# A change to a kernel

A Trainium2 kernel in raw Bass. Each change is traced through the code before it is run; then its result is given, and at the end why.

## The inputs

The reference program's inputs, by name, type and shape:

~~~text
r_dense_features: float32 [2048, 128]
ids: int32 [2048, 26]
tbl_0: float32 [12500, 128]
tbl_1: float32 [125000, 128]
tbl_2: float32 [1000, 128]
tbl_3: float32 [12500, 128]
tbl_4: float32 [1000, 128]
tbl_5: float32 [12500, 128]
tbl_6: float32 [1000, 128]
tbl_7: float32 [1000, 128]
tbl_8: float32 [1000, 128]
tbl_9: float32 [1250, 128]
tbl_10: float32 [1000, 128]
tbl_11: float32 [1250, 128]
tbl_12: float32 [12500, 128]
tbl_13: float32 [1250, 128]
tbl_14: float32 [1000, 128]
tbl_15: float32 [12500, 128]
tbl_16: float32 [1000, 128]
tbl_17: float32 [1250, 128]
tbl_18: float32 [1000, 128]
tbl_19: float32 [12500, 128]
tbl_20: float32 [12500, 128]
tbl_21: float32 [1000, 128]
tbl_22: float32 [12500, 128]
tbl_23: float32 [12500, 128]
tbl_24: float32 [1000, 128]
tbl_25: float32 [1000, 128]
W_top1: float32 [607, 512]
b_top1: float32 [512]
W_top2: float32 [512, 256]
b_top2: float32 [256]
W_top3: float32 [256, 1]
~~~

## The kernel

This version passes the check below. Lines that stand in the diff are not repeated here, as marked.

~~~python
from contextlib import ExitStack
import numpy as np
import concourse.bass as bass
from concourse import mybir
ALU = mybir.AluOpType
ACT = mybir.ActivationFunctionType
F32 = mybir.dt.float32
F32R = mybir.dt.float32r
I32 = mybir.dt.int32
P = 128
FEATURES = 26
VECTORS = FEATURES + 1
SLOT = 32
QUAD = P // SLOT
TWICE = 3
SECOND = VECTORS
GROUPS = P // SLOT
JJ = (VECTORS - TWICE) // GROUPS
MOVING = VECTORS - 1
SUBS = 2
TILE = SUBS * P
BATCHES = 4
BQ = P // QUAD // BATCHES
UPPER1, UPPER2 = 512, 256
M1, M2 = UPPER1 // P, UPPER2 // P
LOOKED_UP = [2, 4, 6, 7, 8, 10]
GATHERED = [f for f in range(FEATURES) if f not in LOOKED_UP]
ORDER = LOOKED_UP + GATHERED + [FEATURES]
NL, NG = len(LOOKED_UP), len(GATHERED)
CHUNKS = 8
HALVES = 2
# ... lines 32 to 41 stand in the diff
def gathered_block(u, g):
    return LB + u * GB + g
def looked_up_block(l):
    return l // 2
def ends_block(l):
    return l % 2 == 1 or l == NL - 1
LAST_OF_ROWS = [gathered_block(u, GB - 1) for u in range(SUBS)]
def bank_of(block):
    return block % 2
def blocks_in(bank, blocks=BLOCKS):
# ... lines 52 to 65 stand in the diff
            return ctx.enter_context(nc.sbuf_tensor(name, shape, dt))
        def psum(name, shape):
            return ctx.enter_context(nc.psum_tensor(name, shape, F32))
        def sem(name):
            return ctx.enter_context(nc.semaphore(name))
        w1_hi = sb("w1_hi", [P, JJ, UPPER1], F32R)
        w1_lo = sb("w1_lo", [P, JJ, UPPER1], F32R)
        wd_raw = sb("wd_raw", [P, 2, UPPER1], F32)
        w2_raw = sb("w2_raw", [P, M1, UPPER2], F32)
        wd_sum = sb("wd_sum", [P, UPPER1], F32)
        wd_hi = sb("wd_hi", [P, UPPER1], F32R)
        wd_lo = sb("wd_lo", [P, UPPER1], F32R)
# ... lines 78 to 83 stand in the diff
        rown_sb = sb("rown_sb", [P, CHUNKS], F32)
        table_hi = sb("table_hi", [P, NL, CHUNKS, P], F32R)
        table_lo = sb("table_lo", [P, NL, CHUNKS, P], F32R)
# ... lines 87 to 107 stand in the diff
        in_vectors = [stage[:, i * one:(i + 1) * one] for i in range(2)]
        in_rows = [rows[1][:].rearrange("p v d -> p (v d)")[:, i * one:(i + 1) * one] for i in range(2)]
        in_work = [work[:, i * one:(i + 1) * one] for i in range(NL - 4)]
        table_raw = [x.rearrange("p (c d) -> p c d", c=CHUNKS) for x in in_vectors + in_rows + in_work]
        ps_v = [psum(f"ps_v{b}", [P, 512]) for b in range(2)]
        ps_g = [psum(f"ps_g{b}", [P, BQ, P]) for b in range(2)]
        ps_h = [psum(f"ps_h{b}", [P, 512]) for b in range(2)]
        rown_in = sem("rown_in")
        eye_in = sem("eye_in")
        table_in = [sem(f"table_in{l}") for l in range(NL)]
        small_weights_in = sem("small_weights_in")
        w1_in = sem("w1_in")
        rounded = sem("rounded")
        summed = sem("summed")
        table_split = sem("table_split")
        work_free = sem("work_free")
        weights_split = sem("weights_split")
# ... lines 125 to 131 stand in the diff
        spread_in = sem("spread_in")
        onehot_made = sem("onehot_made")
        onehot_used = sem("onehot_used")
        turned = [sem(f"turned{b}") for b in range(2)]
        vectors_out = [sem(f"vectors_out{b}") for b in range(2)]
        x_hi_out = sem("x_hi_out")
        x_split = sem("x_split")
        products = [sem(f"products{b}") for b in range(2)]
        act_moved = sem("act_moved")
        dve_moved = sem("dve_moved")
        act_group0 = sem("act_group0")
        dve_group0 = sem("dve_group0")
        pairs_hi_out = sem("pairs_hi_out")
        pairs_split = sem("pairs_split")
# ... lines 146 to 165 stand in the diff
                           + ((ahead + 1) * blocks_in(bank, STEPS) + FREE))
                sp.dma_start(samples(out, n, ahead).rearrange("b o -> o b"), y).then_inc(stored, 16)
                sp.wait_ge(stored, n * 16 + (ahead + 1) * 16)
                sp.sem_inc(y_sent, 1)
            sp.sem_inc(y_sent, FREE)
            load_idx(0, 0, 0)
            load_spread(0, 0)
            sp.dma_start(rown_sb[:], row_numbers).then_inc(rown_in, 16)
            for l in range(NL):
                sp.dma_start(table_raw[l], small_tables[:, l]).then_inc(table_in[l], 16)
                if l == 1:
                    load_idx(0, 0, 1)
                    sp.dma_start(eye_sb[:], eye).then_inc(eye_in, 16)
# ... lines 179 to 209 stand in the diff
            store(0, tiles - 1)
        @block.gpsimd
        def _(pool):
            with pool.Fori(0, tiles) as t:
                for u in range(SUBS):
                    pool.wait_ge(idx_in[u], t * 16 + 16)
                    pool.wait_ge(rows_used[u], t + FREE)
                    pool.sem_inc(gathering, 1)
                    for n, f in enumerate(GATHERED):
                        nc.gpsimd.indirect_dma_start(
                            rows[u][:, n, :], None, tables[f],
                            bass.IndirectOffsetOnAxis(ap=idx[u][:, f:f + 1], axis=0),
                        ).then_inc(rows_in[u][n // 4], 16)
        @block.tensor
        def _(pe):
            def bank_free(t, b):
                pe.wait_ge(vectors_out[bank_of(b)], bank_uses(t, b) + FREE)
            def look_up(t, l):
                b = looked_up_block(l)
                if l % 2 == 0:
                    bank_free(t, b)
                to = ps_v[bank_of(b)][:, (l % 2) * TILE:(l % 2 + 1) * TILE]
                for c in range(CHUNKS):
                    if c % HC == 0:
                        pe.wait_ge(onehot_made, t * (NL * HALVES) + (l * HALVES + c // HC + 1))
                    nc.tensor.matmul(to, table_hi[:, l, c, :], onehot[:, l % RING, c, :], start=c == 0, stop=False)
                    last = nc.tensor.matmul(to, table_lo[:, l, c, :], onehot[:, l % RING, c, :],
# ... lines 237 to 255 stand in the diff
            def multiply_pairs(t, u, k):
                before = t * (SUBS * BATCHES) + (u * BATCHES + k - 1 + BANKS)
                pe.wait_ge(act_moved, before)
                pe.wait_ge(dve_moved, before)
                for q in range(BQ):
                    s = u * P + (k * BQ + q) * QUAD
                    last = nc.tensor.matmul(
                        ps_g[k % 2][:, q, 0:QUAD * MOVING],
                        vectors[:, s:s + QUAD, :].rearrange("p s v -> p (s v)"),
                        vectors[:, s:s + QUAD, VECTORS - MOVING:VECTORS], start=True, stop=True)
                last.then_inc(products[k % 2], 1)
            def step_free(t, step):
                pe.wait_ge(layer_read[step % 2], t * blocks_in(step % 2, STEPS) + (step // 2 + FREE))
            def three(step, w_hi, w_lo, a_hi, a_lo, first=False, last=False):
                to = ps_h[step % 2][:, 0:TILE]
                nc.tensor.matmul(to, w_hi, a_hi, start=first, stop=False)
                nc.tensor.matmul(to, w_lo, a_hi, start=False, stop=False)
# ... lines 273 to 280 stand in the diff
                    pe.wait_ge(pairs_split, t * (SUBS * 2) + SUBS * 2)
                for k in range(JJ):
                    last = three(m, w1_hi[:, k, c], w1_lo[:, k, c], pairs_hi[:, k, :], pairs_lo[:, k, :],
                                 last=k == JJ - 1)
                last.then_inc(layer[m % 2], 1)
            def layer2(t, m):
                step_free(t, M1 + m)
                c = slice(m * P, m * P + P)
                for k in range(M1):
                    if m == 0:
                        pe.wait_ge(r1_split, t * M1 + (k + 1))
                    last = three(M1 + m, w2_hi[:, k, c], w2_lo[:, k, c], r1_hi[:, k, :], r1_lo[:, k, :],
# ... lines 293 to 336 stand in the diff
                layer2(tiles - 1, m)
            layer3(tiles - 1)
        def block_places(b):
            bank = ps_v[bank_of(b)]
            if b < LB:
                n = min(2, NL - 2 * b)
# ... lines 343 to 349 stand in the diff
            n = min(TWICE - 2 * b, 2)
            if n > 0:
                return (ps_v[bank_of(b)][:, 0:n * TILE].rearrange("p (v s) -> p v s", v=n),
                        vectors[:, :, SECOND + 2 * b:SECOND + 2 * b + n].rearrange("p s v -> p v s"))
        def column(s, j):
            return s * MOVING + j - (VECTORS - MOVING)
        def samples_of(k, s):
            first = k * BQ * QUAD + s
            return slice(first, first + (BQ - 1) * QUAD + 1, QUAD)
        def share(u, k, s, g):
            frm = ps_g[k % 2][SLOT * s:SLOT * s + SLOT, :, column(s, TWICE + g):column(s + 1, 1):GROUPS]
            return pairs[u][SLOT * g:SLOT * g + SLOT, :, samples_of(k, s)], frm.rearrange("p q j -> p j q")
        def share_of_first(u, k, s):
            frm = ps_g[k % 2][SLOT * s:SLOT * s + TWICE, :, column(s, 1):column(s, TWICE)]
            return pairs[u][0:TWICE, 0:TWICE - 1, samples_of(k, s)], frm.rearrange("p q j -> p j q")
        @block.scalar
        def _(act):
            def block_out(t, b):
                if bank_of(b) == 0:
                    act.wait_ge(turned[0], bank_uses(t, b) + 1)
                    if b in LAST_OF_ROWS:
                        act.sem_inc(rows_used[LAST_OF_ROWS.index(b)], 1)
                    if second_place(b):
                        frm, to = second_place(b)
# ... lines 374 to 384 stand in the diff
                    for s in ACT_SAMPLES:
                        last = nc.scalar.copy(*share(u, k, s, g))
                    if g == 0:
                        last.then_inc(act_group0, 1)
                act.wait_ge(act_group0, t * (SUBS * BATCHES) + (u * BATCHES + k + 1))
                for s in ACT_SAMPLES:
                    last = nc.scalar.copy(*share_of_first(u, k, s))
                last.then_inc(act_moved, 1)
            def round_pairs(t, u, h):
                moved = u * BATCHES + (h + 1) * BATCHES // 2 + BANKS
                act.wait_ge(act_moved, t * (SUBS * BATCHES) + moved)
                act.wait_ge(dve_moved, t * (SUBS * BATCHES) + moved)
                a, b = h * P // 2, (h + 1) * P // 2
                nc.scalar.copy(pairs_hi[:, :, u * P + a:u * P + b], pairs[u][:, :, a:b]).then_inc(pairs_hi_out, 1)
            def layer_out(t, step):
                bank = step % 2
                act.wait_ge(layer[bank], t * blocks_in(bank, STEPS) + (step // 2 + 1))
                frm = ps_h[bank][:, 0:TILE]
                if step < M1:
                    bias = b1_sb[:, step:step + 1]
                    nc.scalar.activation(r1[:, step, :], frm, ACT.Relu, bias=bias)
                    last = nc.scalar.activation(r1_hi[:, step, :], frm, ACT.Relu, bias=bias)
                elif step < M1 + M2:
                    m = step - M1
                    last = nc.scalar.activation(r2[:, m, :], frm, ACT.Relu, bias=b2_sb[:, m:m + 1])
                else:
# ... lines 411 to 416 stand in the diff
            for bank in range(2):
                act.sem_inc(layer_read[bank], FREE)
            act.dma_start(w3_sb[:], w3).then_inc(small_weights_in, 16)
            act.dma_start(b1_sb[:], b1).then_inc(small_weights_in, 16)
            act.dma_start(b2_sb[:], b2).then_inc(small_weights_in, 16)
            for l in range(NL):
                act.wait_ge(table_in[l], 16)
                nc.scalar.copy(table_hi[:, l], table_raw[l]).then_inc(rounded, 1)
                if l == 1:
                    act.wait_ge(table_split, 2)
                if l == NL - 1:
                    block_out(0, looked_up_block(0))
            act.wait_ge(small_weights_in, 16 * 5)
            nc.scalar.copy(w2_hi[:], w2_raw[:]).then_inc(rounded, 1)
# ... lines 431 to 475 stand in the diff
        def _(dve):
            def half_used(t, l, h):
                if ends_block(l) and h == HALVES - 1:
                    b = looked_up_block(l)
                    dve.wait_ge(turned[bank_of(b)], bank_uses(t, b) + 1)
                else:
                    dve.wait_ge(onehot_used, t * (NL * HALVES - LB) + (l * HALVES - l // 2 + h + 1))
            def make_onehot(t, l, halves=range(HALVES), first=False):
                for h in halves:
                    if l >= RING:
                        half_used(t, l - RING, h)
                    elif not first:
                        half_used(t - 1, max(i for i in range(NL) if i % RING == l), h)
                    for c in range(h * HC, (h + 1) * HC):
                        last = nc.vector.tensor_scalar(onehot[:, l % RING, c, :], spread[:, l, :], rown_sb[:, c:c + 1],
                                                       None, ALU.is_equal)
                    last.then_inc(onehot_made, 1)
            def block_out(t, b):
                if bank_of(b) == 1:
                    dve.wait_ge(turned[1], bank_uses(t, b) + 1)
                    if b in LAST_OF_ROWS:
                        dve.sem_inc(rows_used[LAST_OF_ROWS.index(b)], 1)
                    if second_place(b):
                        frm, to = second_place(b)
# ... lines 500 to 509 stand in the diff
                    for s in DVE_SAMPLES:
                        last = nc.vector.tensor_copy(*share(u, k, s, g))
                    if g == 0:
                        last.then_inc(dve_group0, 1)
                dve.wait_ge(dve_group0, t * (SUBS * BATCHES) + (u * BATCHES + k + 1))
                for s in DVE_SAMPLES:
                    last = nc.vector.tensor_copy(*share_of_first(u, k, s))
                last.then_inc(dve_moved, 1)
            def split_pairs(t, u, h):
                dve.wait_ge(pairs_hi_out, t * (SUBS * 2) + (u * 2 + h + 1))
                a, b = h * P // 2, (h + 1) * P // 2
                nc.vector.tensor_tensor(pairs_lo[:, :, u * P + a:u * P + b], pairs[u][:, :, a:b],
                                        pairs_hi[:, :, u * P + a:u * P + b].bitcast(F32), ALU.subtract
                                        ).then_inc(pairs_split, 1)
            def split_r1(t, m):
# ... lines 525 to 530 stand in the diff
                dve.wait_ge(rounded, done)
                nc.vector.tensor_tensor(table_lo[:, l], table_raw[l], table_hi[:, l].bitcast(F32),
                                        ALU.subtract).then_inc(table_split, 1)
            dve.wait_ge(rown_in, 16)
            dve.wait_ge(spread_in, 16)
            make_onehot(0, 0, first=True)
            split_table(0, 1)
            split_table(1, 2)
            make_onehot(0, 1, first=True)
            split_table(2, 3)
            make_onehot(0, 2)
            split_table(3, 4)
            dve.wait_ge(table_split, 4)
            dve.sem_inc(rows_used[1], FREE)
            make_onehot(0, 3)
            split_table(4, 5)
            make_onehot(0, 4)
            split_table(5, 6)
            dve.wait_ge(table_split, 6)
# ... lines 550 to 605 stand in the diff
    for i in range(FEATURES):
        row[i, FEATURES] = P + i
        for j in range(i + 1, FEATURES):
            row[i, j] = at
            at += 1
    def row_of(i, j):
        return row[min(ORDER[i], ORDER[j]), max(ORDER[i], ORDER[j])]
    where = np.full((JJ, GROUPS, SLOT), -1)
    for j in range(TWICE, VECTORS):
        for i in range(j):
            where[(j - TWICE) // GROUPS, (j - TWICE) % GROUPS, i if i >= TWICE else SECOND + i] = row_of(i, j)
    for j in range(1, TWICE):
        for i in range(j):
            where[j - 1, 0, i] = row_of(i, j)
    return where.reshape(JJ, P)
def kernel(**inputs):
    import concourse.bacc as bacc
    from concourse.bass_utils import run_bass_kernel_spmd
    a = {k: np.asarray(v) for k, v in inputs.items()}
    where = pair_rows()
    w1 = a["W_top1"]
    w1_pairs = np.zeros((JJ, P, UPPER1), w1.dtype)
    w1_pairs[where >= 0] = w1[where[where >= 0]]
    small = np.zeros((NL, CHUNKS * P, P), np.float32)
    for l, f in enumerate(LOOKED_UP):
        small[l, :len(a[f"tbl_{f}"])] = a[f"tbl_{f}"]
# ... lines 632 to 638 stand in the diff
        "b1": np.ascontiguousarray(a["b_top1"].reshape(M1, P).T),
        "w2": a["W_top2"],
        "b2": np.ascontiguousarray(a["b_top2"].reshape(M2, P).T),
        "w3": np.ascontiguousarray(a["W_top3"].reshape(M2, P).T),
        "eye": np.eye(P, dtype=np.float32),
        "row_numbers": np.arange(CHUNKS * P, dtype=np.float32).reshape(CHUNKS, P).T.copy(),
    }
    for f in GATHERED:
        data[f"tbl_{f}"] = a[f"tbl_{f}"]
    nc = bacc.Bacc("TRN2", target_bir_lowering=False, num_devices=1)
    d = {k: nc.dram_tensor(f"in_{k}", v.shape, mybir.dt.from_np(v.dtype), kind="ExternalInput").ap()
         for k, v in data.items()}
    out = nc.dram_tensor("out_y", (a["ids"].shape[0], 1), F32, kind="ExternalOutput").ap()
    build_dlrm_tower(nc, d["ids"], d["looked_ids"], d["dense"], {f: d[f"tbl_{f}"] for f in GATHERED}, d["small_tables"],
                     d["w1_pairs"], d["w1_dense"], d["b1"], d["w2"], d["b2"], d["w3"], d["eye"],
                     d["row_numbers"], out)
    r = run_bass_kernel_spmd(nc, [{f"in_{k}": v for k, v in data.items()}], core_ids=[0])
    return r.results[0]["out_y"]
~~~

## The check

Each version is built for the chip and then run in the instruction-level simulator with its race detector on. The run must end, and the outputs must be finite and agree with the reference within bounds. A version can fail by a data race, a semaphore race, a deadlock, NaN or inf, wrong values, a read of memory that it has not written, or a refusal by the build. The simulator fills memory that was never written with NaN and refuses most reads of bytes that still belong to an earlier tile.

## Change 1, to the kernel above

~~~diff
--- before.py
+++ after.py
@@ -32,10 +32,11 @@
 HC = CHUNKS // HALVES
 RING = 2
 LB = -(-NL // 2)
-GB = -(-(NG + 1) // 4)
+GB = -(-NG // 4)
 BLOCKS = LB + SUBS * GB
-TURNED_AFTER_STEP = [[0, 1], [2, 3], [4, 5]]
-TURNED_AFTER_BATCH = [[0, 1], [2, 3], [4, 5], []]
+TURNED_AFTER_LOOKUP = {4: [(0, 0)], 5: [(0, 2)]}
+TURNED_AFTER_STEP = {0: [(0, 1), (0, 4)], 1: [(0, 3), (1, 1)]}
+TURNED_AFTER_BATCH = [[(1, 0)], [(1, 2), (1, 3)], [(1, 4)], []]
 ACT_SAMPLES, DVE_SAMPLES = (0, 1, 2), (3,)
 FREE = 1
 BANKS = 2
@@ -52,14 +53,12 @@
     return (blocks - bank + 1) // 2
 def bank_uses(t, block):
     return t * blocks_in(bank_of(block)) + blocks_in(bank_of(block), block)
-def gathered_vectors(g):
-    return range(4 * g, min(4 * g + 4, NG + 1))
 def gathers(g):
-    return min(4 * g + 4, NG) - 4 * g
+    return range(4 * g, min(4 * g + 4, NG))
 STEPS = M1 + M2 + 1
 def build_dlrm_tower(nc, ids, looked_ids, dense, tables, small_tables, w1_pairs, w1_dense, b1, w2, b2, w3, eye,
                      row_numbers, out):
-    tiles = dense.shape[0] // TILE
+    tiles = ids.shape[0] // TILE
     ctx = ExitStack()
     with ctx:
         def sb(name, shape, dt):
@@ -78,6 +77,7 @@
         w2_hi = sb("w2_hi", [P, M1, UPPER2], F32R)
         w2_lo = sb("w2_lo", [P, M1, UPPER2], F32R)
         w3_sb = sb("w3_sb", [P, M2], F32)
+        ones = sb("ones", [P, 1], F32)
         b1_sb = sb("b1_sb", [P, M1], F32)
         b2_sb = sb("b2_sb", [P, M2], F32)
         eye_sb = sb("eye_sb", [P, P], F32)
@@ -87,21 +87,23 @@
         idx = [sb(f"idx{u}", [P, FEATURES], I32) for u in range(SUBS)]
         spread = sb("spread", [P, NL, TILE], I32)
         onehot = sb("onehot", [P, RING, CHUNKS, TILE], F32R)
-        rows = [sb(f"rows{u}", [P, NG + 1, P], F32) for u in range(SUBS)]
+        rows = [sb(f"rows{u}", [P, NG, P], F32) for u in range(SUBS)]
         vectors = sb("vectors", [P, TILE, SLOT], F32)
+        x = sb("x", [P, TILE], F32)
         x_hi = sb("x_hi", [P, TILE], F32R)
         x_lo = sb("x_lo", [P, TILE], F32R)
         pairs_hi = sb("pairs_hi", [P, JJ, TILE], F32R)
         pairs_lo = sb("pairs_lo", [P, JJ, TILE], F32R)
         r1_hi = sb("r1_hi", [P, M1, TILE], F32R)
         r1_lo = sb("r1_lo", [P, M1, TILE], F32R)
-        work = sb("work", [P, SUBS * JJ * P + (M1 + M2 + 1) * TILE], F32)
+        work = sb("work", [P, SUBS * JJ * P + (M1 + M2 + 3) * TILE], F32)
         at = SUBS * JJ * P
         pairs = [work[:, u * JJ * P:(u + 1) * JJ * P].rearrange("p (k s) -> p k s", k=JJ)
                  for u in range(SUBS)]
         r1 = work[:, at:at + M1 * TILE].rearrange("p (m s) -> p m s", m=M1)
         r2 = work[:, at + M1 * TILE:at + (M1 + M2) * TILE].rearrange("p (m s) -> p m s", m=M2)
-        y = work[0:1, at + (M1 + M2) * TILE:at + (M1 + M2 + 1) * TILE]
+        weighted = work[:, at + (M1 + M2) * TILE:at + (M1 + M2 + 2) * TILE].rearrange("p (m s) -> p m s", m=2)
+        y = work[0:1, at + (M1 + M2 + 2) * TILE:at + (M1 + M2 + 3) * TILE]
         w1_raw = work[:, 0:JJ * UPPER1].rearrange("p (k n) -> p k n", k=JJ)
         stage = vectors[:].rearrange("p s v -> p (s v)")
         one = CHUNKS * P
@@ -125,7 +127,7 @@
         w1_split = sem("w1_split")
         pads_zeroed = sem("pads_zeroed")
         idx_in = [sem(f"idx_in{u}") for u in range(SUBS)]
-        dense_in = [sem(f"dense_in{u}") for u in range(SUBS)]
+        dense_in = sem("dense_in")
         rows_in = [[sem(f"rows_in{u}_{g}") for g in range(GB)] for u in range(SUBS)]
         rows_used = [sem(f"rows_used{u}") for u in range(SUBS)]
         gathering = sem("gathering")
@@ -146,20 +148,21 @@
         layer = [sem(f"layer{b}") for b in range(2)]
         layer_read = [sem(f"layer_read{b}") for b in range(2)]
         r1_split = sem("r1_split")
+        r2_weighted = sem("r2_weighted")
         stored = sem("stored")
         y_sent = sem("y_sent")
         block = ctx.enter_context(nc.Block())
         @block.sync
         def _(sp):
-            def samples(x, n, ahead, u=0, count=TILE):
-                return x[ahead * TILE + u * P:, :][bass.ds(n * TILE, count), :]
+            def samples(a, n, ahead, u=0, count=TILE):
+                return a[ahead * TILE + u * P:, :][bass.ds(n * TILE, count), :]
             def load_spread(n, ahead):
                 sp.dma_start(spread[:], looked_ids[:, ahead * TILE:][:, bass.ds(n * TILE, TILE)]
                              .partition_broadcast(P)).then_inc(spread_in, 16)
             def load_idx(n, ahead, u):
                 sp.dma_start(idx[u][:], samples(ids, n, ahead, u, P)).then_inc(idx_in[u], 16)
-            def load_dense(n, ahead, u):
-                sp.dma_start(rows[u][:, NG, :], samples(dense, n, ahead, u, P)).then_inc(dense_in[u], 16)
+            def load_dense(n, ahead):
+                sp.dma_start(x[:], dense[:, ahead * TILE:][:, bass.ds(n * TILE, TILE)]).then_inc(dense_in, 16)
             def store(n, ahead):
                 bank = (STEPS - 1) % 2
                 sp.wait_ge(layer_read[bank], n * blocks_in(bank, STEPS)
@@ -179,31 +182,33 @@
                 if l == 3:
                     sp.dma_start(wd_raw[:], w1_dense).then_inc(small_weights_in, 16)
                     sp.dma_start(w2_raw[:], w2.rearrange("(k p) n -> p k n", p=P)).then_inc(small_weights_in, 16)
-            load_dense(0, 0, 0)
-            sp.wait_ge(rows_used[1], FREE)
-            load_dense(0, 0, 1)
+            load_dense(0, 0)
             sp.wait_ge(work_free, 1)
             sp.dma_start(w1_raw, w1_pairs).then_inc(w1_in, 16)
             def load_next(n, ahead, u):
                 for g in range(GB):
-                    if gathers(g):
-                        sp.wait_ge(rows_in[u][g], n * (16 * gathers(g)) + ahead * (16 * gathers(g)))
+                    each = 16 * len(gathers(g))
+                    sp.wait_ge(rows_in[u][g], n * each + ahead * each)
                 load_idx(n, ahead, u)
-                sp.wait_ge(rows_used[u], n + (ahead + FREE))
-                load_dense(n, ahead, u)
+            def load_next_dense(n, ahead):
+                sp.wait_ge(x_split, n + ahead)
+                load_dense(n, ahead)
             def load_next_spread(n, ahead):
                 sp.wait_ge(onehot_made, n * (NL * HALVES) + ahead * (NL * HALVES))
                 load_spread(n, ahead)
             load_next(0, 1, 0)
             load_next_spread(0, 1)
+            load_next_dense(0, 1)
             load_next(0, 1, 1)
             load_next(0, 2, 0)
             load_next_spread(0, 2)
+            load_next_dense(0, 2)
             store(0, 0)
             load_next(0, 2, 1)
             with sp.Fori(0, tiles - 3) as t:
                 load_next(t, 3, 0)
                 load_next_spread(t, 3)
+                load_next_dense(t, 3)
                 store(t, 1)
                 load_next(t, 3, 1)
             store(0, tiles - 2)
@@ -237,19 +242,18 @@
                                             start=False, stop=c == CHUNKS - 1)
                     if c % HC == HC - 1:
                         last.then_inc(turned[bank_of(b)] if ends_block(l) and c == CHUNKS - 1 else onehot_used, 1)
-            def turn(t, u, some):
-                for g in some:
-                    if gathers(g):
-                        pe.wait_ge(rows_in[u][g], t * (16 * gathers(g)) + 16 * gathers(g))
-                    if g == GB - 1:
-                        pe.wait_ge(dense_in[u], t * 16 + 16)
+            def turn(t, some):
+                for u, g in some:
                     b = gathered_block(u, g)
+                    each = 16 * len(gathers(g))
+                    pe.wait_ge(rows_in[u][g], t * each + each)
                     bank_free(t, b)
-                    for n, v in enumerate(gathered_vectors(g)):
+                    for n, v in enumerate(gathers(g)):
                         last = nc.tensor.transpose(ps_v[bank_of(b)][:, n * P:(n + 1) * P],
                                                    rows[u][:, v, :], eye_sb[:])
                     last.then_inc(turned[bank_of(b)], 1)
             def vectors_ready(t, u):
+                pe.wait_ge(x_split, t + 1)
                 ready = gathered_block(u + 1, 0)
                 for bank in range(2):
                     pe.wait_ge(vectors_out[bank], t * blocks_in(bank) + (blocks_in(bank, ready) + FREE))
@@ -273,8 +277,6 @@
                 return nc.tensor.matmul(to, w_hi, a_lo, start=False, stop=last)
             def layer1(t, m):
                 step_free(t, m)
-                if m == 0:
-                    pe.wait_ge(x_split, t * SUBS + SUBS)
                 c = slice(m * P, m * P + P)
                 three(m, wd_hi[:, c], wd_lo[:, c], x_hi[:], x_lo[:], first=True)
                 if m == 0:
@@ -293,44 +295,44 @@
                                  first=k == 0, last=k == M1 - 1)
                 last.then_inc(layer[(M1 + m) % 2], 1)
             def layer3(t):
-                bank = (M1 + M2) % 2
                 step_free(t, M1 + M2)
-                for m in range(M2):
-                    step = M1 + m
-                    pe.wait_ge(layer_read[step % 2], t * blocks_in(step % 2, STEPS) + (step // 2 + 1 + FREE))
-                    last = nc.tensor.matmul(ps_h[bank][0:1, 0:TILE], w3_sb[:, m:m + 1], r2[:, m, :],
-                                            start=m == 0, stop=m == M2 - 1)
-                last.then_inc(layer[bank], 1)
+                pe.wait_ge(r2_weighted, t * M2 + M2)
+                nc.tensor.matmul(ps_h[(M1 + M2) % 2][0:1, 0:TILE], ones[:], weighted[:, M2 - 1, :],
+                                 start=True, stop=True).then_inc(layer[(M1 + M2) % 2], 1)
+            def multiply_first(t):
+                vectors_ready(t, 0)
+                for k in range(BATCHES):
+                    multiply_pairs(t, 0, k)
+                    turn(t, TURNED_AFTER_BATCH[k])
+            def multiply_second(t):
+                vectors_ready(t, 1)
+                for k in range(BATCHES):
+                    multiply_pairs(t, 1, k)
             for l in range(NL):
                 pe.wait_ge(table_split, l + 1)
                 look_up(0, l)
             pe.wait_ge(eye_in, 16)
-            turn(0, 0, range(GB))
+            for l in range(NL):
+                turn(0, TURNED_AFTER_LOOKUP.get(l, []))
+            for m in range(M2):
+                turn(0, TURNED_AFTER_STEP[m])
             pe.wait_ge(pads_zeroed, 1)
-            vectors_ready(0, 0)
-            for k in range(BATCHES):
-                multiply_pairs(0, 0, k)
-            turn(0, 1, range(GB))
-            pe.wait_ge(weights_split, 1)
+            multiply_first(0)
             with pe.Fori(0, tiles - 1) as t:
-                vectors_ready(t, 1)
-                for k in range(BATCHES):
-                    multiply_pairs(t, 1, k)
+                multiply_second(t)
+                pe.wait_ge(weights_split, 1)
                 look_up(t + 1, 0)
                 look_up(t + 1, 1)
                 for m in range(M1):
                     layer1(t, m)
                     look_up(t + 1, 2 + m)
-                for n in range(3):
-                    turn(t + 1, 0, TURNED_AFTER_STEP[n])
-                    layer2(t, n) if n < M2 else layer3(t)
-                vectors_ready(t + 1, 0)
-                for k in range(BATCHES):
-                    multiply_pairs(t + 1, 0, k)
-                    turn(t + 1, 1, TURNED_AFTER_BATCH[k])
-            vectors_ready(tiles - 1, 1)
-            for k in range(BATCHES):
-                multiply_pairs(tiles - 1, 1, k)
+                    turn(t + 1, TURNED_AFTER_LOOKUP.get(2 + m, []))
+                for m in range(M2):
+                    layer2(t, m)
+                    turn(t + 1, TURNED_AFTER_STEP[m])
+                layer3(t)
+                multiply_first(t + 1)
+            multiply_second(tiles - 1)
             for m in range(M1):
                 layer1(tiles - 1, m)
             for m in range(M2):
@@ -343,7 +345,7 @@
                 return (bank[:, 0:n * TILE].rearrange("p (v s) -> p v s", v=n),
                         vectors[:, :, 2 * b:2 * b + n].rearrange("p s v -> p v s"))
             u, g = divmod(b - LB, GB)
-            n, first = len(gathered_vectors(g)), NL + 4 * g
+            n, first = len(gathers(g)), NL + 4 * g
             return (bank[:, 0:n * P].rearrange("p (v s) -> p v s", v=n),
                     vectors[:, u * P:(u + 1) * P, first:first + n].rearrange("p s v -> p v s"))
         def second_place(b):
@@ -374,11 +376,9 @@
                         nc.scalar.copy(to, frm)
                     frm, to = block_places(b)
                     nc.scalar.copy(to, frm).then_inc(vectors_out[0], 1)
-            def dense_out(t, u):
-                b = gathered_block(u, GB - 1)
-                act.wait_ge(vectors_out[bank_of(b)], bank_uses(t, b) + (1 + FREE))
-                nc.scalar.copy(x_hi[:, u * P:(u + 1) * P], vectors[:, u * P:(u + 1) * P, VECTORS - 1]
-                               ).then_inc(x_hi_out, 1)
+            def dense_out(t):
+                act.wait_ge(dense_in, t * 16 + 16)
+                nc.scalar.copy(x_hi[:], x[:]).then_inc(x_hi_out, 1)
             def move(t, u, k):
                 act.wait_ge(products[k % 2], t * (SUBS * 2) + (u * 2 + k // 2 + 1))
                 for g in range(GROUPS):
@@ -411,6 +411,18 @@
                     act.wait_ge(y_sent, t + FREE)
                     last = nc.scalar.copy(y, ps_h[bank][0:1, 0:TILE])
                 last.then_inc(layer_read[bank], 1)
+            def first_products_out(t):
+                for k in range(BATCHES):
+                    move(t, 0, k)
+                    if k % 2:
+                        round_pairs(t, 0, k // 2)
+                    for u, g in TURNED_AFTER_BATCH[k]:
+                        block_out(t, gathered_block(u, g))
+            def second_products_out(t):
+                for k in range(BATCHES):
+                    move(t, 1, k)
+                    if k % 2:
+                        round_pairs(t, 1, k // 2)
             act.sem_inc(rows_used[0], FREE)
             act.sem_inc(vectors_out[0], FREE)
             act.sem_inc(act_moved, BANKS)
@@ -431,45 +443,32 @@
             block_out(0, looked_up_block(4))
             act.wait_ge(w1_in, 16)
             nc.scalar.copy(w1_hi[:], w1_raw).then_inc(rounded, 1)
-            for g in range(GB):
-                block_out(0, gathered_block(0, g))
-            dense_out(0, 0)
+            for u, g in sum(TURNED_AFTER_LOOKUP.values(), []) + sum(TURNED_AFTER_STEP.values(), []):
+                block_out(0, gathered_block(u, g))
+            dense_out(0)
             act.wait_ge(summed, 1)
             nc.scalar.copy(wd_hi[:], wd_sum[:]).then_inc(rounded, 1)
             act.wait_ge(w1_split, 1)
-            for k in range(BATCHES):
-                move(0, 0, k)
-                if k % 2:
-                    round_pairs(0, 0, k // 2)
-            for g in range(GB):
-                block_out(0, gathered_block(1, g))
-            dense_out(0, 1)
+            first_products_out(0)
             with act.Fori(0, tiles - 1) as t:
-                for k in range(BATCHES):
-                    move(t, 1, k)
-                    if k % 2:
-                        round_pairs(t, 1, k // 2)
+                second_products_out(t)
                 for m in range(M1):
                     if m % 2 == 0:
                         block_out(t + 1, m // 2)
                     layer_out(t, m)
+                    for u, g in TURNED_AFTER_LOOKUP.get(1 + m, []):
+                        block_out(t + 1, gathered_block(u, g))
+                dense_out(t + 1)
                 block_out(t + 1, LB - 1)
-                for n in range(3):
-                    for g in TURNED_AFTER_STEP[n]:
-                        block_out(t + 1, gathered_block(0, g))
-                    layer_out(t, M1 + n)
-                dense_out(t + 1, 0)
-                for k in range(BATCHES):
-                    move(t + 1, 0, k)
-                    if k % 2:
-                        round_pairs(t + 1, 0, k // 2)
-                    for g in TURNED_AFTER_BATCH[k]:
-                        block_out(t + 1, gathered_block(1, g))
-                dense_out(t + 1, 1)
-            for k in range(BATCHES):
-                move(tiles - 1, 1, k)
-                if k % 2:
-                    round_pairs(tiles - 1, 1, k // 2)
+                for u, g in TURNED_AFTER_LOOKUP.get(NL - 1, []):
+                    block_out(t + 1, gathered_block(u, g))
+                for m in range(M2):
+                    layer_out(t, M1 + m)
+                    for u, g in TURNED_AFTER_STEP[m]:
+                        block_out(t + 1, gathered_block(u, g))
+                layer_out(t, M1 + M2)
+                first_products_out(t + 1)
+            second_products_out(tiles - 1)
             for step in range(STEPS):
                 layer_out(tiles - 1, step)
         @block.vector
@@ -500,10 +499,11 @@
                         nc.vector.tensor_copy(to, frm)
                     frm, to = block_places(b)
                     nc.vector.tensor_copy(to, frm).then_inc(vectors_out[1], 1)
-            def dense_out(t, u):
-                dve.wait_ge(x_hi_out, t * SUBS + (u + 1))
-                nc.vector.tensor_tensor(x_lo[:, u * P:(u + 1) * P], vectors[:, u * P:(u + 1) * P, VECTORS - 1],
-                                        x_hi[:, u * P:(u + 1) * P].bitcast(F32), ALU.subtract).then_inc(x_split, 1)
+            def dense_out(t):
+                dve.wait_ge(dense_in, t * 16 + 16)
+                nc.vector.tensor_copy(vectors[:, :, VECTORS - 1], x[:])
+                dve.wait_ge(x_hi_out, t + 1)
+                nc.vector.tensor_tensor(x_lo[:], x[:], x_hi[:].bitcast(F32), ALU.subtract).then_inc(x_split, 1)
             def move(t, u, k):
                 dve.wait_ge(products[k % 2], t * (SUBS * 2) + (u * 2 + k // 2 + 1))
                 for g in range(GROUPS):
@@ -525,6 +525,33 @@
                 dve.wait_ge(layer_read[m % 2], t * blocks_in(m % 2, STEPS) + (m // 2 + 1 + FREE))
                 nc.vector.tensor_tensor(r1_lo[:, m, :], r1[:, m, :], r1_hi[:, m, :].bitcast(F32),
                                         ALU.subtract).then_inc(r1_split, 1)
+            def weigh(t, m):
+                step = M1 + m
+                dve.wait_ge(layer_read[step % 2], t * blocks_in(step % 2, STEPS) + (step // 2 + 1 + FREE))
+                w = w3_sb[:, m:m + 1]
+                if m == 0:
+                    last = nc.vector.tensor_scalar(weighted[:, m, :], r2[:, m, :], w, None, ALU.mult)
+                else:
+                    dve.wait_ge(r2_weighted, t * M2 + m)
+                    last = nc.vector.scalar_tensor_tensor(weighted[:, m, :], r2[:, m, :], w, weighted[:, m - 1, :],
+                                                          ALU.mult, ALU.add)
+                last.then_inc(r2_weighted, 1)
+            def first_products_out(t):
+                for k in range(BATCHES):
+                    move(t, 0, k)
+                    if k == 2:
+                        split_pairs(t, 0, 0)
+                    for u, g in TURNED_AFTER_BATCH[k]:
+                        block_out(t, gathered_block(u, g))
+                split_pairs(t, 0, 1)
+            def second_products_out(t, last=False):
+                for k in range(BATCHES):
+                    move(t, 1, k)
+                    if k == 2:
+                        split_pairs(t, 1, 0)
+                    if not last:
+                        make_onehot(t + 1, k // HALVES, [k % HALVES])
+                split_pairs(t, 1, 1)
             dve.sem_inc(vectors_out[1], FREE)
             dve.sem_inc(dve_moved, BANKS)
             def split_table(l, done):
@@ -550,56 +577,47 @@
             dve.sem_inc(work_free, 1)
             make_onehot(0, 5)
             block_out(0, 1)
-            for g in range(GB):
-                block_out(0, gathered_block(0, g))
-                if g == 1:
-                    nc.vector.memset(vectors[:, :, SECOND + TWICE:SLOT], 0.0).then_inc(pads_zeroed, 1)
+            nc.vector.memset(vectors[:, :, SECOND + TWICE:SLOT], 0.0).then_inc(pads_zeroed, 1)
+            nc.vector.memset(ones[:], 1.0)
+            for u, g in sum(TURNED_AFTER_LOOKUP.values(), []) + sum(TURNED_AFTER_STEP.values(), []):
+                block_out(0, gathered_block(u, g))
             dve.wait_ge(small_weights_in, 16 * 5)
             nc.vector.tensor_tensor(wd_sum[:], wd_raw[:, 0, :], wd_raw[:, 1, :], ALU.add).then_inc(summed, 1)
             dve.wait_ge(rounded, NL + 2)
             nc.vector.tensor_tensor(w1_lo[:], w1_raw, w1_hi[:].bitcast(F32), ALU.subtract).then_inc(w1_split, 1)
             dve.wait_ge(w1_split, 1)
-            dense_out(0, 0)
-            for k in range(BATCHES):
-                move(0, 0, k)
-                if k % 2:
-                    split_pairs(0, 0, k // 2)
+            dense_out(0)
+            first_products_out(0)
             nc.vector.tensor_tensor(w2_lo[:], w2_raw[:], w2_hi[:].bitcast(F32), ALU.subtract)
             dve.wait_ge(rounded, NL + 3)
             nc.vector.tensor_tensor(wd_lo[:], wd_sum[:], wd_hi[:].bitcast(F32), ALU.subtract).then_inc(weights_split, 1)
-            for g in range(GB):
-                block_out(0, gathered_block(1, g))
-            dense_out(0, 1)
             with dve.Fori(0, tiles - 1) as t:
                 dve.wait_ge(spread_in, t * 16 + 32)
-                for k in range(BATCHES):
-                    move(t, 1, k)
-                    if k == 2:
-                        split_pairs(t, 1, 0)
-                    make_onehot(t + 1, k // HALVES, [k % HALVES])
-                split_pairs(t, 1, 1)
-                for m in range(M1):
-                    make_onehot(t + 1, 2 + m)
-                    split_r1(t, m)
-                    if m == 2:
-                        block_out(t + 1, 1)
-                for g in sum(TURNED_AFTER_STEP, []):
-                    block_out(t + 1, gathered_block(0, g))
-                dense_out(t + 1, 0)
-                for k in range(BATCHES):
-                    move(t + 1, 0, k)
-                    if k == 2:
-                        split_pairs(t + 1, 0, 0)
-                    for g in TURNED_AFTER_BATCH[k]:
-                        block_out(t + 1, gathered_block(1, g))
-                split_pairs(t + 1, 0, 1)
-                dense_out(t + 1, 1)
-            for k in range(BATCHES):
-                move(tiles - 1, 1, k)
-                if k % 2:
-                    split_pairs(tiles - 1, 1, k // 2)
+                second_products_out(t)
+                make_onehot(t + 1, 2)
+                make_onehot(t + 1, 3)
+                split_r1(t, 0)
+                make_onehot(t + 1, 4)
+                split_r1(t, 1)
+                block_out(t + 1, 1)
+                make_onehot(t + 1, 5)
+                split_r1(t, 2)
+                for u, g in TURNED_AFTER_LOOKUP[4]:
+                    block_out(t + 1, gathered_block(u, g))
+                split_r1(t, 3)
+                for u, g in TURNED_AFTER_LOOKUP[5]:
+                    block_out(t + 1, gathered_block(u, g))
+                dense_out(t + 1)
+                for m in range(M2):
+                    weigh(t, m)
+                    for u, g in TURNED_AFTER_STEP[m]:
+                        block_out(t + 1, gathered_block(u, g))
+                first_products_out(t + 1)
+            second_products_out(tiles - 1, last=True)
             for m in range(M1):
                 split_r1(tiles - 1, m)
+            for m in range(M2):
+                weigh(tiles - 1, m)
 def pair_rows():
     row = {}
     at = P + FEATURES
@@ -632,7 +650,7 @@
     data = {
         "ids": a["ids"],
         "looked_ids": np.ascontiguousarray(a["ids"][:, LOOKED_UP].T),
-        "dense": a["r_dense_features"],
+        "dense": np.ascontiguousarray(a["r_dense_features"].T),
         "small_tables": np.ascontiguousarray(small.reshape(NL, CHUNKS, P, P).transpose(2, 0, 1, 3)),
         "w1_pairs": np.ascontiguousarray(w1_pairs.transpose(1, 0, 2)),
         "w1_dense": np.stack([w1[:P], w1[-P:]], axis=1),
~~~

### Trace

1. The diff, in order.
- Constants: `GB` goes from 6 to 5. `TURNED_AFTER_*` now list `(u, g)` pairs in a new order. `gathers(g)` becomes a range.
- SBUF: adds `ones`, `x` and `weighted`; `rows[u]` loses its dense column; `work` grows by 2*TILE.
- Semaphores: one `dense_in`; new `r2_weighted`; `x_split` and `x_hi_out` now count once per tile.
- SP: `load_dense` fills `x` under a wait on `x_split`; `load_next` no longer waits on `rows_used`.
- PE: `turn` walks pairs; `vectors_ready` waits on `x_split`; `layer3` is one matmul with `ones`; the loop is regrouped.
- ACT: new `dense_out` and block order.
- DVE: new `dense_out`, `weigh`, memsets and block order.
- Host: `dense` is transposed.

2. Block numbers. `NL`=6 and `NG`=20, so `LB`=3, `GB`=5, `BLOCKS`=13. Blocks 0-2 are lookups, u=0 has blocks 3-7 and u=1 has 8-12. The PE turns 3 (after lookup 4), 5 (after lookup 5), then 4, 7 (step 0), 6, 9 (step 1), 8, 10, 11, 12 (batches). Do the per-bank counts, which come from block numbers, still match? Bank 0 sees 0, 2, 4, 6, 8, 10, 12 and bank 1 sees 1, 3, 5, 7, 9, 11. Each bank is ascending, so `bank_uses` is right. Block 3 goes into bank 1 and lookups 4 and 5 into bank 0, so block 2 is untouched. `vectors_ready(t, 0)` needs four blocks per bank (0, 2, 4, 6 and 1, 3, 5, 7), and `vectors_ready(t, 1)` needs 7 and 6. Both are right.

3. Space, in bytes per partition: w1 24576, wd_raw and w2_raw 8192, wd_sum/hi/lo 6144, w2 hi/lo 8192, small tensors 580, tables 49152, idx 208, spread 6144, onehot 16384, rows 20480, vectors 32768, x/x_hi/x_lo 3072, pairs hi/lo 12288, r1 hi/lo 8192, work 15360. The sum is 211732. The Trainium skill's SBUF page gives about 208 KiB usable. It fits, with about 1,100 bytes over for padding. `w1_raw` takes 3072 of 3840 elements of `work`; `weighted` starts at 3072, past it. The two `in_rows` blocks take 2048 of 2560 elements of `rows[1]`.

4. `x`. Could a load overwrite `x` early? Load n+ahead waits `x_split` >= n+ahead, which DVE raises after its copy to `vectors`, after `x_hi_out` from ACT, and at the subtraction. All three reads precede it. `dense_in` therefore has one load in flight at a time. Is column 26 of `vectors` free when `dense_out(t+1)` writes it? DVE has passed every `products` wait of `second_products_out(t)`, so the matmuls of tile t are done. Overwriting `x_hi`: ACT does so after `layer_out(t, 3)`, which waits for the last layer-1 group. `x_lo` follows `split_r1(t, 3)`. The column copy has no increment of its own, but the subtraction behind it on DVE carries `x_split`, and `vectors_ready` waits for it. These close.

5. `layer3` and `weigh`. `ones` is written before DVE's first `r2_weighted` increment, which PE awaits. `weigh(t, 1)` waits `r2_weighted` >= 2t+1 before reading `weighted[:, 0]`, so the same-engine dependency is covered. `weighted` is read again only after `r2_weighted` reaches 2t+2; its next write comes after `layer_read` counts of tile t+1, which follow `layer3(t)`. The operands are SBUF fp32, and the `[P, 1]` scalars are legal on DVE. The result, one partition by 256 columns, is within a bank.

6. Deadlock. In the loop PE does lookup 4, turn 3, layer1 3, lookup 5, turn 5, layer2 0, turns 4 and 7, layer2 1, turns 6 and 9, layer3. DVE does onehot 5, `split_r1` 2, block 3, `split_r1` 3, block 5, `dense_out`, `weigh` 0, block 7, `weigh` 1, block 9. Turn 5 needs block 3 out, which DVE performs before needing anything after turn 5. Layer2 0 needs `split_r1` 3, which comes before block 5. ACT takes `layer_out` 3, `dense_out`, block 2, `layer_out` 4, block 4, `layer_out` 5, block 6, `layer_out` 6. Turn 6 needs block 4 out, due before `layer_out` 5. `layer3` needs `weigh` 1, which needs only `layer_out` 5. `load_next_dense(0, 1)` waits `x_split` >= 1, raised in the prologue by DVE without any store. No cycle appears.

7. `rows`. What now releases a `rows[u]` buffer to the gathers? The unchanged line `LAST_OF_ROWS = [gathered_block(u, GB - 1) for u in range(SUBS)]` gives [7, 12]. At either block, `block_out` waits `turned` and then does `sem_inc(rows_used[...], 1)`. For u=1 the PE order is 9, 8, 10, 11, 12, so block 12 is truly last. For u=0 the order is 3, 5, 4, 7, 6: `0: [(0, 1), (0, 4)], 1: [(0, 3), (1, 1)]`. Block 7 is not last; block 6, which is (0, 3), comes after it and reads `rows[0][:, 12:16, :]`.

8. The consequence at tile 0. In the prologue PE turns 4, 7, then 6. Block 7 is bank 1, so DVE waits `turned[1]` >= bank_uses(0, 7)+1 = 4 and raises `rows_used[0]` from 1 to 2. Pool, in trip t=1, u=0, waits `rows_used[0]` >= 1+FREE = 2 and gathers tile 1 into `rows[0][:, n, :]` for n = 0..19. Entries 12-15 are the rows that the transposes of block 6 read through `rows[u][:, v, :]`. Those transposes are issued after block 7's, and they also wait in `bank_free(0, 6)` for ACT to empty block 4. So the `turned[1]` value DVE observed says nothing of them.

9. Is there another order between these accesses? `idx_in[0]` comes from `load_next(0, 1, 0)`, which waits only on `rows_in`, the completion of tile 0's gathers. The preceding Pool trip (t=0, u=1) waits `rows_used[1]` >= 1, the initial FREE. `gathering` is incremented but has no printed wait. `load_next` used to wait on `rows_used` for the dense load, a wait on the same count, so it would not help either. Nothing places block 6's reads before the gathers of entries 12-15. In the loop the gap is wider, since layer2 1 lies between turns 7 and 6.

10. Semaphore side of that count: ACT gives the initial FREE of `rows_used[0]` and DVE the later increments. Pool's first wait needs 1, and DVE's increment depends on gathers that follow that wait, so no mixing arises there.

11. Weighing. Counts, operands, space and slot-free waits close. One fault remains, met at the first reuse of `rows[0]`: the tile 1 gather writes entries 12-15 unordered with PE's transposes of tile 0's block 6. The gathers of entries 0-11 are issued first, so timing may keep the values right, but the two accesses lack an order on every schedule. The forecast is a data race in SBUF between the gather DMA and the PE read.

Verdict before the run: it fails with a data race (chance of passing: 5 in 100).

### Result

The version failed with a data race.

~~~text
RaceCondition: Single-core race (core 0)
WRITE(rows0) without proper synchronization with prior op READ(rows0) which is PE instruction #113, but this WRITE is only synchronized with PE instructions through #112. The current op is SDMA packets on SWDGE queue 0 (qPoolDynamic) engines 0,1,2,3,4,5,6,7,8,9,10,11,12,13,14,15 (#52 on engine 0).
Prior Instruction I-465 :  PE Matmult wait:S[vectors_out0]>=4 out=[dt.float32@ps_v0_set:[[512, 128], [1, 128]]] in=[dt.float32@eye_sb_set:[[128, 128], [1, 128]], dt.float32@rows0_set+1536:[[2560, 128], [1, 128]]] start_tensor_calc=True stop_tensor_calc=True is_transpose=True tile_size=(128, 128) tile_position=(0, 0) 
Current Instruction I-232 :  PL DMACopy out=[dt.float32@rows0_set+1536:[[2560, 128], [1, 128]]] in=[dt.float32@in_tbl_18_set:[[128, 1000], [1, 128]], dt.int32@idx0_set+18:[[26, 128], [1, 1]], R[Pool_last_index_230]] queue=qPoolDynamic mode=Copy oob_is_err=True cce_op=AluOpType.bypass single_packet=False ant_dge_precooked=False  update:S[rows_in0_3]+=16
~~~

## Trying a fix

Steps 7 to 9 found this: PE #113 reads entry 12 (`rows0+1536`), while block 7's release covers PE only through #112. A repair must release `rows_used[0]` at block 6; correcting `LAST_OF_ROWS` does so and keeps the change's turn order.

~~~diff
--- before.py
+++ after.py
@@ -47,5 +47,5 @@
 def ends_block(l):
     return l % 2 == 1 or l == NL - 1
-LAST_OF_ROWS = [gathered_block(u, GB - 1) for u in range(SUBS)]
+LAST_OF_ROWS = [gathered_block(0, GB - 2), gathered_block(1, GB - 1)]
 def bank_of(block):
     return block % 2
~~~

Block 6 is in bank 0, so ACT waits `turned[0]` >= 4 at tile 0, after every transpose of `rows[0]`, then releases it. ACT already gives the initial FREE, so the counts stay. The release comes slightly later, but block 6 needs only ACT's emptying of block 4, so no cycle arises. Space is unchanged. The remaining risk is a second fault that the first one hid, in the regrouped loop or the new `x` and `weighted` traffic. Chance of passing: 85 in 100.

The patched version passed the check.

The pass bears out block 6 as the release point for `rows[0]`. It cures the fault: the gathers of the next tile into `rows[0]` now wait until ACT has reached `block_out` of block 6 and seen its turn complete. "A repair must release `rows_used[0]` at block 6" is too strict: a release at any later point that is ordered after block 6's transposes would also remove this race. The patched version was not run on a chip. The forecast's "needs only ACT's emptying of block 4" is false: block 6's turn also waits for `rows_in[0][3]` and stands behind turn 7, which waits for DVE to empty block 5. No cycle follows.

## Why change 1 failed

The deciding rule, from the code and the message: a buffer's release must follow its last reader. Before the change g ran upward within each u, so block `GB - 1` was last and its release covered every reader.

On a chip. Values could be wrong too: no other printed wait orders that DMA behind the reads. Not run.

The trace in hindsight. The forecast was right, by the true cause. Steps 7 and 8 decided it.

Step 6 is false in "needs only `layer_out` 5". `weigh(t, 1)` also waits `r2_weighted` >= 2t+1, and on DVE it stands behind block 7's `block_out`, which waits for turn 7. The PE issues that turn before layer2 1, so the conclusion of no cycle holds.

Step 9 holds for `gathering`: the lines marked in the kernel all stand in the diff, none of them waits on it, and the message agrees that nothing orders the pair. The patched version settles the doubts over space, counts and deadlock as far as the simulator goes.

To carry over. When a change reorders the readers of a buffer, recompute which reader is last and check that the release is ordered after every reader, especially where a constant such as `GB - 1` was equal to the old order's end.
